# A change to a kernel

A Trainium2 kernel in raw Bass. Each change is traced through the code before it is run; then its result is given, and at the end why.

## The inputs

The reference program's inputs, by name, type and shape:

~~~text
L0_attn_x: float32 [4, 1024, 128]
L0_attn_in_proj_w: float32 [128, 512]
L0_attn_in_proj_b: float32 [512]
L0_attn_conv_w: float32 [256, 1, 4]
L0_attn_conv_b: float32 [256]
L0_attn_x_proj_w: float32 [256, 288]
L0_attn_x_proj_b: float32 [288]
L0_attn_dt_proj_w: float32 [16, 256]
L0_attn_dt_proj_b: float32 [256]
L0_attn_D: float32 [256]
L0_attn_out_proj_w: float32 [256, 128]
L0_attn_out_proj_b: float32 [128]
L0_ffn_Wg: float32 [128, 8]
L0_ffn_bg: float32 [8]
L0_ffn_Wt: float32 [128, 1]
L0_ffn_bt: float32 [1]
L0_ffn_W1: float32 [8, 128, 512]
L0_ffn_b1: float32 [8, 512]
L0_ffn_W2: float32 [8, 512, 128]
L0_ffn_b2: float32 [8, 128]
L0_c: float32 [4, 128]
L0_wmod: float32 [128, 768]
L1_attn_qkv_w: float32 [384, 128]
L1_attn_out_w: float32 [128, 128]
L1_ffn_wqkv: float32 [2, 128, 1536]
L1_ffn_q_scale: float32 [2, 64]
L1_ffn_k_scale: float32 [2, 64]
L1_ffn_wo: float32 [2, 512, 128]
L1_ffn_ln_g: float32 [2, 128]
L1_ffn_ln_b: float32 [2, 128]
L1_ffn_w1: float32 [2, 128, 682]
L1_ffn_b1: float32 [2, 682]
L1_ffn_w2: float32 [2, 341, 128]
L1_ffn_b2: float32 [2, 128]
L1_c: float32 [4, 128]
L1_wmod: float32 [128, 768]
~~~

## The kernel

This version passes the check below. Parts that the changes do not touch are left out, as marked.

~~~python
from contextlib import ExitStack
import numpy as np
import concourse.bass as bass
from concourse import mybir
ALU = mybir.AluOpType
ACT = mybir.ActivationFunctionType
F32 = mybir.dt.float32
F16 = mybir.dt.float16
F32R = mybir.dt.float32r
AX_X = mybir.AxisListType.X
P = 128
NB = 4
L = 1024
T = NB * L
TILE = 512
PAIRS = T // (2 * TILE)
XCW = L + 4
NS = 16
EPS = 1e-5
LN_EXP = "natural_log_exp_and_others"
# ... lines 21 to 30 left out
    def sb(self, name, shape, dt=F32):
        return self.stack.enter_context(self.nc.sbuf_tensor(self.prefix + name, shape, dt))
    def ps(self, name, shape, dt=F32):
        return self.stack.enter_context(self.nc.psum_tensor(self.prefix + name, shape, dt))
    def sem(self, name):
        self.sems.append(self.nc.alloc_semaphore(name=self.prefix + name))
        return self.sems[-1]
def cols(t, n=TILE):
    return bass.ds(t * n, n)
# ... lines 40 to 43 left out
def product(nc, out, w, x, start, stop):
    for n, (i, j) in enumerate(((0, 0), (0, 1), (1, 0))):
        last = nc.tensor.matmul(out, w[i].bitcast(F32R), x[j].bitcast(F32R), start=start and n == 0, stop=stop and n == 2)
    return last
def split_parts(nc, tag, arrays, loaded=None, n_loads=0):
# ... lines 49 to 58 left out
            def _(dve):
                if loaded is not None:
                    dve.wait_ge(loaded, n_loads)
                n = 0
                for (full, hi, lo), (full2, hi2, _lo2) in pieces():
                    upper(nc.vector, hi2, full2).then_inc(hi_done, 1)
                    upper(nc.vector, hi, full).then_inc(hi_done, 1)
                    n += 2
                    dve.wait_ge(hi_done, n)
                    lower(nc.vector, lo, full, hi).then_inc(lo_done, 1)
            @block.gpsimd
            def _(pool):
                n = 0
                for _first, (full2, hi2, lo2) in pieces():
                    pool.wait_ge(hi_done, n + 1)
                    n += 2
                    lower(nc.gpsimd, lo2, full2, hi2).then_inc(lo_done, 1)
def modulation(nc, tag, cT, wmod, loaded, n_loads, mod):
    with PhaseMemory(nc, tag) as m:
# ... lines 78 to 85 left out
        step = m.sem("step")
        with nc.Block() as block:
            @block.scalar
            def _(act):
                act.wait_ge(loaded, n_loads)
                nc.scalar.activation(silu_c[:, :], cT[:, :], ACT.Silu).then_inc(silu_done, 1)
            @block.tensor
            def _(pe):
                pe.wait_ge(silu_done, 1)
                for j in range(6):
                    last = nc.tensor.matmul(acc[:, j, :], wmod[:, j * P:(j + 1) * P], silu_c[:, :], start=True, stop=True)
                last.then_inc(mm_done, 1)
            @block.vector
            def _(dve):
# ... lines 100 to 103 left out
                nc.vector.tensor_scalar(mod[:, 1::3, :], raw[:, 1::3, :], 1.0, None, ALU.add).then_inc(step, 1)
                nc.vector.tensor_scalar(sign[:, :, :], raw[:, 2::3, :], 0.0, 2.0, ALU.is_ge, ALU.mult).then_inc(step, 1)
                nc.vector.scalar_tensor_tensor(out=size[:, :, :], in0=raw[:, 2::3, :], scalar=-1.0, in1=raw[:, 2::3, :],
                                               op0=ALU.mult, op1=ALU.max).then_inc(step, 1)
# ... lines 108 to 110 left out
                nc.vector.scalar_tensor_tensor(out=mod[:, 2::3, :], in0=sign[:, :, :], scalar=-1.0, in1=size2[:, :, :],
                                               op0=ALU.add, op1=ALU.mult).then_inc(step, 1)
def layernorm(nc, tag, x, h, center, mean, eps_col, scale, shift, beside=None):
    NT = T // TILE
    with PhaseMemory(nc, tag) as m:
# ... lines 116 to 130 left out
        with nc.Block() as block:
# ... lines 132 to 147 left out
            def _(act):
                nc.scalar.preload_act_table_set(LN_EXP)
# ... lines 150 to 156 left out
                for t in range(NT):
# ... lines 158 to 160 left out
                    nc.scalar.activation(lnv[:, t % 2, :], var[:, t % 2, :], ACT.Ln, bias=eps_col).then_inc(ln_done, 1)
# ... lines 162 to 166 left out
                    nc.scalar.activation(rstd[:, t % 2, :], lnv[:, t % 2, :], ACT.Exp, scale=-0.5).then_inc(rstd_done, 1)
            @block.vector
            def _(dve):
                for t in range(NT):
                    b = t * TILE // L
                    dve.wait_ge(rstd_done, t + 1)
                    if t >= 2:
                        dve.wait_ge(h_done, t - 1)
                    nc.vector.tensor_tensor(xn[:, t % 2, :], cen[:, t % 4, :], rstd[:, t % 2, :], ALU.mult).then_inc(xn_done, 1)
                    dve.wait_ge(xn_done, t + 1)
                    nc.vector.tensor_scalar(h[:, tile(t)], xn[:, t % 2, :], scale[:, b:b + 1], shift[:, b:b + 1],
                                            ALU.mult, ALU.add).then_inc(h_done, 1)
            if beside is not None:
# ... lines 180 to 196 stand in the diff
        silu_done = m.sem("silu_done")
        xp_done = m.sem("xp_done")
# ... lines 199 to 211 stand in the diff
                def in_proj(t):
                    for k in range(4):
                        pe.wait_ge(xc_done, 4 * t + k + 1)
                        nc.tensor.matmul(p_in[:, k, :], W["in_w"][:, k * P:(k + 1) * P], h[:, cols(t)],
                                         start=True, stop=True).then_inc(in_done, 1)
                def x_proj(t, j):
                    for k in range(3):
                        out = p_xp[0:32, 0, :] if k == 0 else p_xp[:, k, :]
# ... lines 220 to 233 stand in the diff
                def step(t, two_on, one_on, j):
                    if two_on is not None:
                        in_proj(t + 2)
                    x_proj(t, j)
                in_proj(0)
                in_proj(1)
                steps(nc.tensor, step)
            @block.scalar
            def _(act):
                def leave_in(t, b, half):
# ... lines 244 to 250 stand in the diff
                                                 bias=W["in_b"][:, k:k + 1]).then_inc(xc_done, 1)
                def silu_conv(t, j):
                    for c in range(2):
                        act.wait_ge(conv_step, 8 * t + 8 + c)
# ... lines 255 to 260 stand in the diff
                def step(t, two_on, one_on, j):
                    if two_on is not None:
# ... lines 263 to 268 stand in the diff
                steps(nc.scalar, step)
            @block.vector
            def _(dve):
                def conv(t, p, half):
                    dve.wait_ge(xc_done, 4 * t + 4 + 2)
# ... lines 274 to 292 stand in the diff
                    dve.wait_ge(dt_done, 2 * t + 2)
                    dve.wait_ge(B_out[j], 8 * t - 8 * j + 16)
                    nc.vector.tensor_scalar(dsB[:, j, :], p_xp[0:32, 0, :], W["dsB_b"], None, ALU.add).then_inc(xp_out, 1)
                    for c in range(2):
# ... lines 297 to 349 stand in the diff
        st_done = m.sem("st_done")
        sum_done = m.sem("sum_done")
        y_done = m.sem("y_done")
        o_done = m.sem("o_done")
        add_done = m.sem("add_done")
        units = [(q, c, q * NG + i, i) for q in range(CH) for c in range(2) for i in range(NG)]
        def place(b, k):
            return U * b + k + b - (1 if k <= PROJECT_AFTER and b > 0 else 0)
        def place_out(b):
            return place(b + 1, PROJECT_AFTER) + 1 if b < NB - 1 else place(b, U - 1) + 1
        outs = {place_out(b): b for b in range(NB)}
        scans = {place(b, k): U * b + k for b in range(NB) for k in range(U)}
        def wait_ring(eng, at):
            if at - ND in outs:
                eng.wait_ge(add_done, outs[at - ND] + 1)
            elif at >= ND:
                eng.wait_ge(st_done, scans[at - ND] + 1)
# ... lines 367 to 372 stand in the diff
                        if n >= 2:
                            sp.wait_ge(inp_done, 8 * (n - 1))
                        sp.dma_start(Bb[:, q % 2, :, :], B_dram[q * NG:(q + 1) * NG, b * L:(b + 1) * L].partition_broadcast(P)
# ... lines 376 to 440 stand in the diff
                    nc.vector.tensor_scalar(diag_D[:, c, :], ident, W["D"][:, c:c + 1], None, ALU.mult).then_inc(init_done, 1)
                nc.vector.tensor_scalar(gate_b[:, :], mod[:, 2, :], W["out_b"], None, ALU.mult).then_inc(init_done, 1)
                def gated(b, c):
                    dve.wait_ge(sum_done, U * b + 28 + 4 * c)
                    nc.vector.tensor_tensor(zs[:, c, b * L:(b + 1) * L], p_y[:, c, :, :].rearrange("q a n -> q (a n)"),
                                            zs[:, c, b * L:(b + 1) * L], ALU.mult).then_inc(y_done, 1)
                def add_output(b):
# ... lines 448 to 450 left out
                    nc.vector.scalar_tensor_tensor(out=xt, in0=ring[place_out(b) % ND][:, :], scalar=mod[:, 2, b:b + 1], in1=xt,
                                                   op0=ALU.mult, op1=ALU.add).then_inc(add_done, 1)
                for b in range(NB):
                    for k in range(U):
                        at = U * b + k
                        dve.wait_ge(dec_done, at + 1)
                        dve.wait_ge(inp_done, at + 1)
                        if at >= NT:
                            dve.wait_ge(sum_done, at - NT + 1)
                        nc.vector.tensor_tensor_scan(st[:, at % NT, :], ring[place(b, k) % ND][:, :], inp[:, at % NI, :], 0.0,
                                                     ALU.mult, ALU.add).then_inc(st_done, 1)
# ... lines 462 to 468 left out
                add_output(NB - 1)
            @block.tensor
            def _(pe):
                def project(b):
                    pe.wait_ge(y_done, 2 * b + 2)
# ... lines 474 to 484 stand in the diff
                        if n == 0:
                            if b > 0:
                                pe.wait_ge(y_done, 2 * b + c - 1)
                            for a in range(2):
                                nc.tensor.matmul(p_y[:, c, a, :], diag_D[:, c, :],
                                                 u[:, c, b * L + a * TILE:b * L + (a + 1) * TILE], start=True, stop=False)
                        pe.wait_ge(st_done, at + 1)
                        for a in range(2):
                            last = nc.tensor.matmul(p_y[:, c, a, :], ident, st[:, at % NT, a * TILE:(a + 1) * TILE],
                                                    start=False, stop=n == NS - 1)
                        last.then_inc(sum_done, 1)
# ... lines 496 to 498 left out
def moe_gate(nc, tag, h, gate_w, gate_b, ident, w_dram, to_split, weights_loaded, n_loads):
    E, NT = 8, T // P
    with PhaseMemory(nc, tag) as m:
# ... lines 502 to 510 left out
        w = m.sb("w", [P, PAIRS, E, NT // PAIRS])
        wT = m.sb("wT", [64, PAIRS, P])
        p_lg = m.ps("p_lg", [P, 2, 512])
        p_wT = m.ps("p_wT", [64, PAIRS, P])
# ... lines 515 to 517 left out
        step = m.sem("step")
# ... lines 519 to 524 left out
        with nc.Block() as block:
            @block.scalar
            def _(act):
                with nc.scalar.Fori(0, PAIRS) as p:
                    for j in range(2):
                        act.wait_ge(lg_mm, 2 * p + j + 1)
                        nc.scalar.activation(hs[:, j, :], h[:, cols(2 * p + j)], ACT.Copy).then_inc(hs_done, 1)
                act.wait_ge(step, 2)
                nc.scalar.activation(ex[:, :, :], gate[:, :, :], ACT.Exp).then_inc(exp_done, 1)
                nc.scalar.activation(ez[:, :], lg[:, :, E], ACT.Exp, scale=-1.0).then_inc(exp_done, 1)
            @block.tensor
            def _(pe):
                nc.tensor.sem_inc(lg_mm, 2)
                with nc.tensor.Fori(0, PAIRS) as p:
                    for j in range(2):
                        pe.wait_ge(hs_done, 2 * p + j + 1)
                        pe.wait_ge(lg_done, 2 * p + j + 1)
                        for q in range(4):
                            last = nc.tensor.matmul(p_lg[:, j, q * 16:q * 16 + E + 1], hs[:, j, q * P:(q + 1) * P],
                                                    gate_w, start=True, stop=True)
                        last.then_inc(lg_mm, 1)
                pe.wait_ge(step, 12)
                for p in range(PAIRS):
                    last = nc.tensor.transpose(p_wT[:, p, :], w[:, p, :, :].rearrange("q e t -> q (e t)"), ident)
                last.then_inc(wT_mm, 1)
            @block.vector
            def _(dve):
                nc.vector.sem_inc(lg_done, 2)
# ... lines 553 to 555 left out
                with nc.vector.Fori(0, PAIRS) as p:
# ... lines 557 to 596 left out
            def _(pool):
                for n, (full, hi, lo) in enumerate(to_split):
                    pool.wait_ge(hi_done, n + 1)
                    lower(nc.gpsimd, lo, full, hi).then_inc(lo_done, 1)
            @block.sync
            def _(sp):
                sp.wait_ge(wT_done, 3)
                sp.dma_start(w_dram.rearrange("p (e t) k -> (e t) p k", e=E), wT[:, :, :]).then_inc(stored, 16)
                sp.wait_ge(stored, 16)
def moe(nc, tag, x, h, w1, b1, w2, b2, w_dram, mod):
    E, K = 8, 4
    NT = T // TILE
    U = NT * E
    ON_ACT = (1, 3)
    H_AT = 3
    with PhaseMemory(nc, tag) as m:
# ... lines 613 to 640 left out
        with nc.Block() as block:
            @block.sync
            def _(sp):
                for t in range(NT):
                    p, j = divmod(t, 2)
                    if t >= 2:
                        sp.wait_ge(mul_done, E * (t - 1))
                        sp.wait_ge(b_done, t - 1)
                    src = w_dram[p:p + 1, :, :].rearrange("p (e t) k -> (p e) (t k)", e=E)[:, j * TILE:(j + 1) * TILE]
                    sp.dma_start(wb[:, j, :, :], src.partition_broadcast(P)).then_inc(w_in[j], 16)
                    sp.dma_start(wT[:, j, :], src).then_inc(w_in[j], 16)
            @block.tensor
            def _(pe):
# ... lines 654 to 666 left out
                def down(n):
# ... lines 668 to 676 left out
                    for i in range(K):
                        pe.wait_ge(lo_done, K * n + i + 1)
                        last = product(nc, p_dn[:, n % 2, :], [z[:, e, i, :] for z in w2],
# ... lines 680 to 687 left out
            def _(act):
                nc.scalar.preload_act_table(ACT.Gelu_apprx_tanh)
                for n in range(U):
                    e = n % E
                    for i in range(K):
                        bias = b1[:, e * K + i:e * K + i + 1]
# ... lines 694 to 697 left out
                        if i in ON_ACT:
                            if n >= 2:
                                act.wait_ge(dn_done, n - 1)
                            nc.scalar.activation(hid_hi[:, n % 2, i, :].bitcast(F32R), p_up[:, i, :], ACT.Gelu_apprx_tanh,
                                                 bias=bias).then_inc(hi_act_done, 1)
# ... lines 703 to 755 left out
QT = P
# ... lines 757 to 775 left out
def rope_qkv(nc, tag, h, qkv_w, rope, qs, k_first, v, vgc, blk, parts, filled, loads, clears):
    NT = T // TILE
    with PhaseMemory(nc, tag) as m:
# ... lines 779 to 803 left out
        with nc.Block() as block:
            @block.tensor
            def _(pe):
                for t in range(NT):
# ... lines 808 to 814 left out
                    for a in range(4):
                        last = nc.tensor.matmul(p_v[:, a, :], h[:, t * TILE + a * P:t * TILE + (a + 1) * P],
# ... lines 817 to 893 left out
def band_attention(nc, tag, qs, k_first, v, vgc, blk, head_mask, cm, ident, qx, kst, parts, q_in, k_in, oT):
    W2 = 2 * QT
    RT, RP = 3, 6
# ... lines 897 to 1209 left out
            def _(pe):
                with nc.tensor.Fori(0, PAIRS) as p:
                    for j in range(2):
                        pe.wait_ge(x_done, 2 * p + j + 1)
                        nc.tensor.matmul(p_o[:, j, :], w, oT[:, cols(2 * p + j)],
                                         start=True, stop=True).then_inc(mm_done, 1)
            @block.vector
            def _(dve):
                nc.vector.sem_inc(x_done, 2)
                with nc.vector.Fori(0, PAIRS) as p:
                    for j in range(2):
                        dve.wait_ge(mm_done, 2 * p + j + 1)
                        xt = x[:, cols(2 * p + j)]
                        nc.vector.scalar_tensor_tensor(out=xt, in0=p_o[:, j, :], scalar=mod_gate(p), in1=xt, op0=ALU.mult,
                                                       op1=ALU.add).then_inc(x_done, 1)
HF = 8
DF = 64
WIN = 64
# ... lines 1228 to 1232 left out
KW = 2 * WIN
# ... lines 1234 to 1240 left out
            def _(act):
                for b in range(NB):
                    lo = b * L
                    nc.scalar.activation(sh[0:64, lo:lo + L], y[0:64, lo:lo + L], ACT.Copy).then_inc(done, 1)
            @block.vector
            def _(dve):
                for b in range(NB):
                    lo = b * L
                    nc.vector.memset(sh[64:P, lo:lo + 1], 0.0).then_inc(zero, 1)
                    nc.vector.tensor_copy(sh[64:P, lo + 1:lo + L], y[64:P, lo:lo + L - 1]).then_inc(done, 1)
def local_attention(nc, tag, W, y, sh, tables, dc, ident, masks, norm_bias, ln_bias):
    NU = 16
    NI = L // QT
    NK = NU // 2
    NH2 = 2 * NI
    RP = 3
    blocks, zsel, sel8 = dc[:, 0:P], dc[:, P:P + 32], dc[:, P + 32:P + 40]
    with PhaseMemory(nc, tag) as m:
# ... lines 1259 to 1317 left out
        with nc.Block() as block:
            @block.sync
            def _(sp):
                for b in range(NB):
                    for j in range(2):
                        t0, t1 = 4 * j, min(4 * j + 4, NI - 1)
                        sp.wait_ge(v_done, NI * b + 4 * j + 4)
                        if b > 0:
                            sp.wait_ge(av_done, NH2 * (b - 1) + 2 * min(4 * j + 5, NI))
                        if b == 0 and j == 0:
                            sp.wait_ge(init, 2)
                        sp.dma_start(v_mid[WIN:P, t0:t0 + 4, :], v[0:WIN, t0:t0 + 4, :]).then_inc(mid_in[j], 16)
                        sp.dma_start(v_mid[0:WIN, t0 + 1:t1 + 1, :], v[WIN:P, t0:t1, :]).then_inc(mid_in[j], 16)
# ... lines 1331 to 1481 left out
            def _(act):
# ... lines 1483 to 1527 left out
                def exponential(H, c):
# ... lines 1529 to 1534 left out
                    nc.scalar.activation(pr[:, H % RP, c, :], ms[:, H % 2, c, :], ACT.Exp, bias=nb[:, H % 2, c:c + 1],
                                         scale=rnq[:, i, 4 * hf + c:4 * hf + c + 1], accum_out=den[:, H % 2, c:c + 1]
# ... lines 1537 to 1584 left out
            def _(dve):
# ... lines 1586 to 1594 left out
                def rotate(u):
# ... lines 1596 to 1602 left out
                    for a in (1, 0):
                        if a == 0:
                            dve.wait_ge(sq_done, u + 1)
                        last = nc.vector.scalar_tensor_tensor(
# ... lines 1607 to 1610 left out
                def scale(ku):
# ... lines 1612 to 1637 left out
                def bias(H):
# ... lines 1639 to 1697 left out
            def _(pool):
                def add(u):
# ... lines 1700 to 1702 left out
                    if z == 0:
                        if n == 0 and b > 0:
                            pool.wait_ge(s_done, NH2 * b)
                        dst = q[:, r, j * TILE:(j + 1) * TILE]
                    else:
                        if u // 2 >= 4:
                            pool.wait_ge(k_done, u // 2 - 3)
                        dst = tsum[:, u // 2 % 4, :]
# ... lines 1711 to 1724 left out
def feed_forward(nc, tag, W, y, sh, center, mean, eps_col):
    NT = T // TILE
    HW = (P, P, HR)
    with PhaseMemory(nc, tag) as m:
# ... lines 1729 to 1757 left out
        with nc.Block() as block:
            @block.tensor
            def _(pe):
# ... lines 1761 to 1767 left out
                def up(t, j, r):
                    n = (3 * j + r) % 2
                    pe.wait_ge(hm_done, 3 * t + r + 1)
                    for a in range(2):
                        last = nc.tensor.matmul(p_u[0:HW[r], 2 * n + a, :],
# ... lines 1773 to 1803 left out
            def _(act):
# ... lines 1805 to 1808 left out
                def inverse_deviation(t, j):
# ... lines 1810 to 1815 left out
                    nc.scalar.activation(rstd[:, j, :], lnv[:, :], ACT.Exp, scale=-0.5).then_inc(rstd_done, 1)
                def step(t, j, ahead):
                    for r in range(3):
                        n = (3 * j + r) % 2
                        act.wait_ge(up_mm, 3 * t + r + 5)
                        act.wait_ge(hm_done, 3 * t + r + 1)
                        nc.scalar.activation(gg[0:HW[r], n, :], p_u[0:HW[r], 2 * n + 1, :], ACT.Gelu,
                                             bias=W["b1"][0:HW[r], 3 + r:4 + r]).then_inc(gelu_done, 1)
                    if ahead >= 2:
                        inverse_deviation(t + 2, j)
                    if ahead >= 3:
                        square(t + 3, 1 - j)
                nc.scalar.sem_inc(sq_done, 2)
                nc.scalar.sem_inc(ln_done, 1)
                nc.scalar.sem_inc(rstd_done, 2)
# ... lines 1831 to 1837 left out
            def _(dve):
                def normalise(t, j):
                    dve.wait_ge(rstd_done, t + 3)
                    dve.wait_ge(fh_done, t + 1)
                    nc.vector.tensor_tensor(xn[:, :], p_c[:, j, :], rstd[:, j, :], ALU.mult).then_inc(xn_done, 1)
                    dve.wait_ge(xn_done, t + 3)
                    dve.wait_ge(up_mm, 3 * t + 1)
                    nc.vector.tensor_scalar(fh[:, j, :], xn[:, :], W["ln"][:, 0:1], W["ln"][:, 1:2],
                                            ALU.mult, ALU.add).then_inc(fh_done, 1)
                def step(t, j, ahead):
                    for r in range(3):
# ... lines 1849 to 1851 left out
                        nc.vector.scalar_tensor_tensor(out=hm[0:HW[r], r, :], in0=p_u[0:HW[r], 2 * n, :],
                                                       scalar=W["b1"][0:HW[r], r:r + 1], in1=gg[0:HW[r], n, :],
                                                       op0=ALU.add, op1=ALU.mult).then_inc(hm_done, 1)
                    dve.wait_ge(down_mm, 3 * t + 6)
                    nc.vector.scalar_tensor_tensor(out=y[:, cols(t)], in0=p_d[:, :], scalar=W["ln"][:, 2:3],
                                                   in1=y[:, cols(t)], op0=ALU.add, op1=ALU.add).then_inc(y_done, 1)
                    if ahead >= 2:
                        normalise(t + 2, j)
                nc.vector.sem_inc(xn_done, 2)
                nc.vector.sem_inc(fh_done, 1)
                nc.vector.sem_inc(hm_done, 2)
                nc.vector.sem_inc(y_done, 1)
# ... lines 1864 to 1866 left out
def add_gated(nc, tag, x, y, gate, out):
    with PhaseMemory(nc, tag) as m:
        done = m.sem("done")
        written = m.sem("written")
        with nc.Block() as block:
            @block.vector
            def _(dve):
                for b in range(NB):
                    xb = x[:, b * L:(b + 1) * L]
                    nc.vector.scalar_tensor_tensor(out=xb, in0=y[:, b * L:(b + 1) * L], scalar=gate[:, b:b + 1], in1=xb,
                                                   op0=ALU.mult, op1=ALU.add).then_inc(done, 1)
            @block.sync
            def _(sp):
                for b in range(NB):
                    sp.wait_ge(done, b + 1)
                    sp.dma_start(out[:, b * L:(b + 1) * L], x[:, b * L:(b + 1) * L]).then_inc(written, 16)
                sp.wait_ge(written, 16 * NB)
def wait_for(nc, loaded, n):
    with nc.Block() as block:
        @block.sync
        def _(sp):
            sp.wait_ge(loaded, n)
def load_weights(nc, mem, vecs0, d):
# ... lines 1890 to 1896 stand in the diff
        def _(sp):
# ... lines 1898 to 1906 stand in the diff
    }
def build(nc, d, out):
    with PhaseMemory(nc, "k_") as g:
        consts = g.sb("consts", [P, 3 * P])
        vecs0 = g.sb("vecs0", [P, 28])
        eps_col = g.sb("eps_col", [P, 1])
        one_col = g.sb("one_col", [P, 1])
        norm_bias = g.sb("norm_bias", [P, 1])
        ln_bias = g.sb("ln_bias", [P, 1])
        mod0 = g.sb("mod0", [P, 6, NB])
        mod1 = g.sb("mod1", [P, 6, NB])
        x = g.sb("x", [P, T])
        constants_set = g.sem("constants_set")
        x_loaded = g.sem("x_loaded")
        with PhaseMemory(nc, "s_") as st:
            cT = [st.sb(f"cT{n}", [P, NB]) for n in range(2)]
            wmod = [st.sb(f"wmod{n}", [P, 6 * P]) for n in range(2)]
            mod_loaded = [st.sem(f"mod_loaded{n}") for n in range(2)]
            with nc.Block() as block:
                @block.sync
                def _(sp):
                    for n in range(2):
                        sp.dma_start(cT[n][:, :], d[f"c{n}T"]).then_inc(mod_loaded[n], 16)
                        sp.dma_start(wmod[n][:, :], d[f"wmod{n}"]).then_inc(mod_loaded[n], 16)
                    sp.dma_start(consts[:, :], d["consts"]).then_inc(x_loaded, 16)
                    sp.dma_start(vecs0[:, :], d["vecs0"]).then_inc(x_loaded, 16)
                    sp.dma_start(x[:, :], d["xT"]).then_inc(x_loaded, 16)
                @block.vector
                def _(dve):
                    nc.vector.memset(eps_col[:, :], EPS).then_inc(constants_set, 1)
                    nc.vector.memset(one_col[:, :], 1.0).then_inc(constants_set, 1)
                    nc.vector.memset(norm_bias[:, :], 0.5 * float(np.log(LN_SCALE))).then_inc(constants_set, 1)
                    nc.vector.memset(ln_bias[:, :], LN_BIAS).then_inc(constants_set, 1)
            for n, mod in enumerate((mod0, mod1)):
                modulation(nc, f"m{n}_", cT[n], wmod[n], mod_loaded[n], 32, mod)
        center, mean, ident = (consts[:, n * P:(n + 1) * P] for n in range(3))
        with PhaseMemory(nc, "a_") as a:
# ... lines 1944 to 1958 stand in the diff
            gw = b.sb("gw", [P, 9 + 9 + 32])
            b2 = b.sb("b2", [8, P])
            h = b.sb("h", [P, T])
            w_dram = nc.dram_tensor("w_scratch", [PAIRS, 64, P], F32, kind="Internal").ap()
            moe_loaded = b.sem("moe_loaded")
            gate_loaded = b.sem("gate_loaded")
            with PhaseMemory(nc, "bw_") as bw:
# ... lines 1966 to 1969 left out
                    def _(sp):
                        sp.dma_start(gw[:, :], d["gate"]).then_inc(gate_loaded, 16)
                        sp.dma_start(w1_full[:, :, :], d["W1"]).then_inc(moe_loaded, 16)
                        sp.dma_start(w2_full[:, :, :, :], d["W2"]).then_inc(moe_loaded, 16)
                        sp.dma_start(b2[:, :], d["b2"]).then_inc(moe_loaded, 16)
                        sp.wait_ge(gate_loaded, 16)
                layernorm(nc, "ln2_", x, h, center, mean, eps_col[:, :], mod0[:, 4, :], mod0[:, 3, :])
                moe_gate(nc, "mg_", h, gw[:, 0:9], gw[:, 9:18], ident, w_dram,
                         [tuple(a[:, :, :].rearrange("q a b -> q (a b)") for a in (w1_full, *w1)),
                          tuple(a[:, :, :, :].rearrange("q a b c -> q (a b c)") for a in (w2_full, *w2))], moe_loaded, 48)
            moe(nc, "mo_", x, h, w1, gw[:, 18:50], w2, b2[:, :], w_dram, mod0)
        with PhaseMemory(nc, "c_") as c:
            qs = c.sb("qs", [P, T])
# ... lines 1983 to 1987 left out
            out_w = c.sb("out_w", [P, P])
            cc = c.sb("cc", [P, HB + P])
            cm = c.sb("cm", [P, 4 * QT + 2 * QT])
            parts = nc.dram_tensor("qk_scratch", [2, HB, ROWS, T], F32, kind="Internal").ap()
# ... lines 1992 to 2014 left out
            with PhaseMemory(nc, "ch_") as ch:
                h = ch.sb("h", [P, T])
                qkv_w = ch.sb("qkv_w", [P, 5 * P])
                rope = ch.sb("rope", [P, 4, L])
                with nc.Block() as block:
                    @block.sync
                    def _(sp):
                        for dst, name in ((qkv_w[:, :], "qkv_w"), (rope[:, :, :], "rope"), (cm[:, :], "cm"),
                                          (out_w[:, :], "out_w1"), (cc[:, :], "cc")):
                            sp.dma_start(dst, d[name]).then_inc(c_loaded, 16)
                        for r in range(2):
                            sp.dma_start(parts[r, :, 0:2, :], d["fill"][r:r + 1, :, :].to_broadcast([HB, 2, T])
                                         ).then_inc(filled, 16)
# ... lines 2028 to 2031 left out
            band_attention(nc, "ba_", qs, k_first, v, vgc, blk, cc[:, 0:HB], cm, ident, qx, kst, parts, q_in, k_in, qs)
            out_project(nc, "op_", x, qs, out_w[:, :], lambda p: mod1[:, 2, bass.ds(p, 1)])
        with PhaseMemory(nc, "d_") as dd:
# ... lines 2035 to 2045 left out
            W = [{"qk": qk_w, "v": [w[:, :] for w in v_w], "wo": wo_w, "w1": w1_w, "w2": w2_w,
# ... lines 2047 to 2053 left out
                    def _(sp):
                        for dst, name in arrays:
                            sp.dma_start(dst, d[name]).then_inc(loaded, 16)
# ... lines 2057 to 2086 left out
def layout(i):
# ... lines 2088 to 2130 left out
    half = np.arange(0, DF, 2, dtype=f)
# ... lines 2132 to 2136 left out
    scale = (base[None, :] ** ((tok - L // 2) / f(WIN // 2))[:, None]).astype(f)
    scale = np.concatenate([scale, scale], -1)
# ... lines 2139 to 2214 left out
~~~

## The check

Each version is built for the chip and then run in the instruction-level simulator with its race detector on. The run must end, and the outputs must be finite and agree with the reference within bounds. A version can fail by a data race, a semaphore race, a deadlock, NaN or inf, wrong values, a read of memory that it has not written, or a refusal by the build. The simulator fills memory that was never written with NaN and refuses most reads of bytes that still belong to an earlier tile.

## Change 1, to the kernel above

~~~diff
--- before.py
+++ after.py
@@ -180,17 +180,19 @@
                 @block.gpsimd
                 def _(pool):
                     beside()
-def mamba_inputs(nc, tag, W, h, u, delta, zs, B_dram):
+def mamba_inputs(nc, tag, W, h, u, delta, w, zs, B_dram, one_col):
     NT = T // TILE
     with PhaseMemory(nc, tag) as m:
-        xc = m.sb("xc", [P, 2, NB * XCW])
+        xc = m.sb("xc", [P, 2, 2 * XCW])
         cv = m.sb("cv", [P, 2, TILE])
         cv2 = m.sb("cv2", [P, 2, TILE])
         xcs = m.sb("xcs", [P, 2, 2, TILE])
+        soft = m.sb("soft", [P, 2, TILE])
         dsB = m.sb("dsB", [32, 2, TILE])
         p_in = m.ps("p_in", [P, 4, 512])
         p_xp = m.ps("p_xp", [P, 3, 512])
         p_dt = m.ps("p_dt", [P, 512])
+        dt_bank = (p_dt[:, :], p_xp[:, 0, :])
         in_done = m.sem("in_done")
         xc_done = m.sem("xc_done")
         conv_step = m.sem("conv_step")
@@ -199,13 +201,13 @@
         xp_out = m.sem("xp_out")
         dt_done = m.sem("dt_done")
         dt_out = m.sem("dt_out")
+        soft_done = m.sem("soft_done")
+        sum_out = m.sem("sum_out")
+        w_out = m.sem("w_out")
         B_out = [m.sem(f"B_out{j}") for j in range(2)]
         def steps(eng, step):
-            with eng.Fori(0, PAIRS - 1) as p:
-                step(2 * p, (p + 1, 0), (p, 1), 0)
-                step(2 * p + 1, (p + 1, 1), (p + 1, 0), 1)
-            step(NT - 2, None, (NB - 1, 1), 0)
-            step(NT - 1, None, None, 1)
+            for t in range(NT):
+                step(t, divmod(t + 2, 2) if t + 2 < NT else None, divmod(t + 1, 2) if t + 1 < NT else None, t % 2)
         with nc.Block() as block:
             @block.tensor
             def _(pe):
@@ -220,14 +222,15 @@
                         lo, hi = (0, 32) if k == 0 else (32 + (k - 1) * P, 32 + k * P)
                         pe.wait_ge(silu_done, 2 * t + 4)
                         pe.wait_ge(xp_out, 3 * t + k + 1)
+                        if k == 0:
+                            pe.wait_ge(dt_out, 4 * t)
                         for c in range(2):
                             last = nc.tensor.matmul(out, W["xp_w"][:, c, lo:hi], xcs[:, j, c, :],
                                                     start=c == 0, stop=c == 1)
                         last.then_inc(xp_done, 1)
                     for c in range(2):
                         pe.wait_ge(xp_out, 3 * t + 4)
-                        pe.wait_ge(dt_out, 2 * t + c + 1)
-                        nc.tensor.matmul(p_dt[:, :], W["dt_w"][:, c * P:(c + 1) * P], dsB[0:16, j, :],
+                        nc.tensor.matmul(dt_bank[c], W["dt_w"][:, c * P:(c + 1) * P], dsB[0:16, j, :],
                                          start=True, stop=True).then_inc(dt_done, 1)
                 nc.tensor.sem_inc(xp_done, 6)
                 nc.tensor.sem_inc(dt_done, 4)
@@ -244,7 +247,10 @@
                     for k in range(4):
                         act.wait_ge(in_done, 4 * t + k + 1)
                         if k < 2:
-                            nc.scalar.activation(xc[:, k, bass.ds(b * XCW + 3 + half * TILE, TILE)], p_in[:, k, :],
+                            if b >= 2:
+                                act.wait_ge(conv_step, 16 * (b - 2) + 17)
+                            at = b % 2 * XCW + 3 + half * TILE
+                            nc.scalar.activation(xc[:, k, at:at + TILE], p_in[:, k, :],
                                                  ACT.Identity, bias=W["in_b"][:, k:k + 1]).then_inc(xc_done, 1)
                         else:
                             nc.scalar.activation(zs[:, k - 2, cols(t)], p_in[:, k, :], ACT.Silu,
@@ -255,6 +261,21 @@
                         act.wait_ge(xp_done, 3 * t + 3)
                         nc.scalar.activation(xcs[:, j, c, :], cv[:, c, :], ACT.Silu,
                                              bias=W["conv_b"][:, c:c + 1]).then_inc(silu_done, 1)
+                def positive(t):
+                    if t > 0:
+                        act.wait_ge(w_out, t)
+                    for c in range(2):
+                        act.wait_ge(dt_done, 2 * t + c + 5)
+                        nc.scalar.activation(soft[:, c, :], dt_bank[c], ACT.Abs, bias=W["dt_b"][:, c:c + 1]).then_inc(dt_out, 1)
+                        nc.scalar.activation(delta[:, c, cols(t)], dt_bank[c], ACT.Relu, bias=W["dt_b"][:, c:c + 1]
+                                             ).then_inc(dt_out, 1)
+                    nc.scalar.preload_act_table_set(LN_EXP)
+                    act.wait_ge(dt_out, 4 * t + 4)
+                    nc.scalar.activation(soft[:, :, :], soft[:, :, :], ACT.Exp, scale=-1.0).then_inc(soft_done, 1)
+                    act.wait_ge(soft_done, 2 * t + 1)
+                    nc.scalar.activation(soft[:, :, :], soft[:, :, :], ACT.Ln, bias=one_col).then_inc(soft_done, 1)
+                    if t + 1 < NT:
+                        nc.scalar.preload_act_table(ACT.Silu)
                 nc.scalar.sem_inc(xc_done, 4)
                 nc.scalar.sem_inc(silu_done, 2)
                 nc.scalar.preload_act_table(ACT.Silu)
@@ -263,6 +284,7 @@
                         leave_in(t + 2, *two_on)
                     if one_on is not None:
                         silu_conv(t + 1, 1 - j)
+                    positive(t)
                 leave_in(0, 0, 0)
                 leave_in(1, 0, 1)
                 silu_conv(0, 0)
@@ -274,19 +296,20 @@
                     for k in range(4):
                         for c in range(2):
                             n = 8 * t + 1 + 2 * k + c
-                            src = xc[:, c, bass.ds(p * XCW + half * TILE + k, TILE)]
-                            w = W["conv_w"][:, c, k:k + 1]
+                            at = p % 2 * XCW + half * TILE + k
+                            src = xc[:, c, at:at + TILE]
+                            tap = W["conv_w"][:, c, k:k + 1]
                             dst = (cv2 if k % 2 == 0 else cv)[:, c, :]
                             if k == 0:
                                 if c == 0:
                                     dve.wait_ge(conv_step, n)
-                                nc.vector.tensor_scalar(dst, src, w, None, ALU.mult).then_inc(conv_step, 1)
+                                nc.vector.tensor_scalar(dst, src, tap, None, ALU.mult).then_inc(conv_step, 1)
                             else:
                                 dve.wait_ge(conv_step, n - 1)
                                 if k == 1:
                                     dve.wait_ge(silu_done, 2 * t + c + 1)
                                 prev = (cv if k % 2 == 0 else cv2)[:, c, :]
-                                nc.vector.scalar_tensor_tensor(out=dst, in0=src, scalar=w, in1=prev, op0=ALU.mult,
+                                nc.vector.scalar_tensor_tensor(out=dst, in0=src, scalar=tap, in1=prev, op0=ALU.mult,
                                                                op1=ALU.add).then_inc(conv_step, 1)
                 def leave_xp(t, j):
                     dve.wait_ge(xp_done, 3 * t + 7)
@@ -297,53 +320,52 @@
                         dve.wait_ge(xp_done, 3 * t + 8 + c)
                         nc.vector.tensor_scalar(u[:, c, cols(t)], p_xp[:, 1 + c, :], W["u_b"][:, c:c + 1], None,
                                                 ALU.add).then_inc(xp_out, 1)
-                    for c in range(2):
-                        dve.wait_ge(dt_done, 2 * t + c + 5)
-                        nc.vector.tensor_scalar(delta[:, c, cols(t)], p_dt[:, :], W["dt_b"][:, c:c + 1], None,
-                                                ALU.add).then_inc(dt_out, 1)
                 nc.vector.sem_inc(xp_out, 3)
-                nc.vector.sem_inc(dt_out, 1)
-                nc.vector.memset(xc[:, :, :].rearrange("q c (b w) -> q c b w", b=NB)[:, :, :, 0:3], 0.0).then_inc(conv_step, 1)
+                nc.vector.memset(xc[:, :, :].rearrange("q c (b w) -> q c b w", b=2)[:, :, :, 0:3], 0.0).then_inc(conv_step, 1)
                 def step(t, two_on, one_on, j):
                     if one_on is not None:
                         conv(t + 1, *one_on)
                     leave_xp(t, j)
                 conv(0, 0, 0)
                 steps(nc.vector, step)
+            @block.gpsimd
+            def _(pool):
+                for t in range(NT):
+                    pool.wait_ge(soft_done, 2 * t + 2)
+                    nc.gpsimd.tensor_tensor(delta[:, :, cols(t)], delta[:, :, cols(t)], soft[:, :, :], ALU.add).then_inc(sum_out, 1)
+                    pool.wait_ge(sum_out, t + 1)
+                    pool.wait_ge(xp_out, 3 * t + 6)
+                    nc.gpsimd.tensor_tensor(w[:, :, cols(t)], u[:, :, cols(t)], delta[:, :, cols(t)], ALU.mult).then_inc(w_out, 1)
             @block.sync
             def _(sp):
                 for j in range(2):
                     nc.sync.sem_inc(B_out[j], 16)
-                with nc.sync.Fori(0, PAIRS) as p:
+                for p in range(PAIRS):
                     for j in range(2):
                         sp.wait_ge(xp_out, 3 * (2 * p + j) + 4)
                         sp.dma_start(B_dram[:, cols(2 * p + j)], dsB[16:32, j, :]).then_inc(B_out[j], 16)
                 for j in range(2):
                     sp.wait_ge(B_out[j], 16 * (PAIRS + 1))
-def mamba_scan(nc, tag, W, x, u, delta, zs, B_dram, ident, one_col, mod):
+def mamba_scan(nc, tag, W, x, u, delta, w, zs, B_dram, ident, mod):
     NG = 4
     CH = NS // NG
     ND = 2
-    NI = 4
+    NI = 3
     NT = 2
     U = 2 * NS
     PROJECT_AFTER = 7
     with PhaseMemory(nc, tag) as m:
-        w = m.sb("w", [P, 2, L])
-        soft = m.sb("soft", [P, L])
-        relu = m.sb("relu", [P, L])
         Bb = m.sb("Bb", [P, 2, NG, L])
         inp = m.sb("inp", [P, NI, L])
         st = m.sb("st", [P, NT, L])
+        out_w = m.sb("out_w", [P, 2, P])
         diag_D = m.sb("diag_D", [P, 2, P])
         gate_b = m.sb("gate_b", [P, NB])
         p_y = m.ps("p_y", [P, 2, 2, 512])
         ring = [m.ps(f"ring{n}", [P, L]) for n in range(ND)]
         B_in = [m.sem(f"B_in{k}") for k in range(2)]
+        out_w_in = m.sem("out_w_in")
         init_done = m.sem("init_done")
-        w_done = m.sem("w_done")
-        soft_step = m.sem("soft_step")
-        delta_done = m.sem("delta_done")
         xb_done = m.sem("xb_done")
         dec_done = m.sem("dec_done")
         inp_done = m.sem("inp_done")
@@ -367,6 +389,7 @@
         with nc.Block() as block:
             @block.sync
             def _(sp):
+                sp.dma_start(out_w[:, :, :], W["out_w"]).then_inc(out_w_in, 16)
                 for b in range(NB):
                     for q in range(CH):
                         n = CH * b + q
@@ -376,65 +399,25 @@
                                      ).then_inc(B_in[q % 2], 16)
             @block.scalar
             def _(act):
-                def positive(b, c, step):
-                    n = 4 * (2 * b + c)
-                    v = delta[:, c, b * L:(b + 1) * L]
-                    if step == 0:
-                        if n > 0:
-                            act.wait_ge(delta_done, 2 * b + c)
-                        nc.scalar.activation(soft[:, :], v, ACT.Abs).then_inc(soft_step, 1)
-                    if step == 1:
-                        nc.scalar.activation(relu[:, :], v, ACT.Relu).then_inc(soft_step, 1)
-                    if step == 2:
-                        act.wait_ge(soft_step, n + 1)
-                        nc.scalar.activation(soft[:, :], soft[:, :], ACT.Exp, scale=-1.0).then_inc(soft_step, 1)
-                    if step == 3:
-                        act.wait_ge(soft_step, n + 3)
-                        nc.scalar.activation(soft[:, :], soft[:, :], ACT.Ln, bias=one_col).then_inc(soft_step, 1)
                 nc.scalar.preload_act_table_set(LN_EXP)
-                for c in range(2):
-                    for step in range(4):
-                        positive(0, c, step)
                 for b in range(NB):
                     for k, (q, c, n, i) in enumerate(units):
-                        if q == 0 and i == 0:
-                            act.wait_ge(delta_done, 2 * b + c + 1)
                         wait_ring(act, place(b, k))
                         nc.scalar.activation(ring[place(b, k) % ND][:, :], delta[:, c, b * L:(b + 1) * L], ACT.Exp,
                                              scale=-float(n + 1)).then_inc(dec_done, 1)
-                        if 6 <= k < 22 and k % 2 == 0 and b + 1 < NB:
-                            positive(b + 1, (k - 6) // 8, (k - 6) // 2 % 4)
                         if k == 23:
                             act.wait_ge(init_done, 3)
                             nc.scalar.activation(x[:, b * L:(b + 1) * L], x[:, b * L:(b + 1) * L], ACT.Identity,
                                                  bias=gate_b[:, b:b + 1]).then_inc(xb_done, 1)
             @block.gpsimd
             def _(pool):
-                def add_positive(b, c):
-                    pool.wait_ge(soft_step, 4 * (2 * b + c) + 4)
-                    nc.gpsimd.tensor_tensor(delta[:, c, b * L:(b + 1) * L], soft[:, :], relu[:, :], ALU.add).then_inc(delta_done, 1)
-                def factor(b, c):
-                    pool.wait_ge(delta_done, 2 * b + c + 1)
-                    if b > 0:
-                        pool.wait_ge(inp_done, U * (b - 1) + 28 + 4 * c)
-                    nc.gpsimd.tensor_tensor(w[:, c, :], u[:, c, b * L:(b + 1) * L], delta[:, c, b * L:(b + 1) * L],
-                                            ALU.mult).then_inc(w_done, 1)
-                for c in range(2):
-                    add_positive(0, c)
-                    factor(0, c)
                 for b in range(NB):
                     for k, (q, c, n, i) in enumerate(units):
                         at = U * b + k
                         pool.wait_ge(B_in[q % 2], 32 * b + 16 * (q // 2) + 16)
-                        pool.wait_ge(w_done, 2 * b + c + 1)
                         if at >= NI:
                             pool.wait_ge(st_done, at - NI + 1)
-                        nc.gpsimd.tensor_tensor(inp[:, at % NI, :], w[:, c, :], Bb[:, q % 2, i, :], ALU.mult).then_inc(inp_done, 1)
-                        if b + 1 < NB:
-                            if k in (13, 21):
-                                add_positive(b + 1, k // 8 - 1)
-                            if k in (27, 31):
-                                factor(b + 1, k // 4 - 6)
+                        nc.gpsimd.tensor_tensor(inp[:, at % NI, :], w[:, c, b * L:(b + 1) * L], Bb[:, q % 2, i, :], ALU.mult).then_inc(inp_done, 1)
             @block.vector
             def _(dve):
                 for c in range(2):
@@ -474,11 +457,12 @@
                     wait_ring(pe, place_out(b))
                     for a in range(2):
                         for c in range(2):
-                            last = nc.tensor.matmul(ring[place_out(b) % ND][:, a * TILE:(a + 1) * TILE], W["out_w"][:, c, :],
+                            last = nc.tensor.matmul(ring[place_out(b) % ND][:, a * TILE:(a + 1) * TILE], out_w[:, c, :],
                                                     zs[:, c, b * L + a * TILE:b * L + (a + 1) * TILE],
                                                     start=c == 0, stop=c == 1)
                     last.then_inc(o_done, 1)
                 pe.wait_ge(init_done, 2)
+                pe.wait_ge(out_w_in, 16)
                 for b in range(NB):
                     for k, (q, c, n, i) in enumerate(units):
                         at = U * b + k
@@ -1890,7 +1874,6 @@
     in_w = mem.sb("in_w", [P, 4 * P])
     xp_w = mem.sb("xp_w", [P, 2, 2 * NS + 2 * P])
     dt_w = mem.sb("dt_w", [NS, 2 * P])
-    out_w = mem.sb("out_w", [P, 2, P])
     loaded = mem.sem("w_loaded")
     with nc.Block() as block:
         @block.sync
@@ -1898,9 +1881,8 @@
             sp.dma_start(in_w[:, :], d["in_w"]).then_inc(loaded, 16)
             sp.dma_start(xp_w[:, :, :], d["xp_w"]).then_inc(loaded, 16)
             sp.dma_start(dt_w[:, :], d["dt_w"]).then_inc(loaded, 16)
-            sp.dma_start(out_w[:, :, :], d["out_w"]).then_inc(loaded, 16)
     return loaded, {
-        "in_w": in_w, "xp_w": xp_w, "dt_w": dt_w, "out_w": out_w,
+        "in_w": in_w, "xp_w": xp_w, "dt_w": dt_w, "out_w": d["out_w"],
         "in_b": vecs0[:, 0:4], "conv_w": vecs0[:, 4:12].rearrange("q (c k) -> q c k", c=2), "conv_b": vecs0[:, 12:14],
         "dsB_b": vecs0[0:32, 14:15], "u_b": vecs0[:, 15:17], "dt_b": vecs0[:, 17:19], "D": vecs0[:, 19:21],
         "out_b": vecs0[:, 21:22],
@@ -1944,15 +1926,16 @@
             w_loaded, W = load_weights(nc, a, vecs0, d)
             u = a.sb("u", [P, 2, T])
             delta = a.sb("delta", [P, 2, T])
+            w = a.sb("w", [P, 2, T])
             zs = a.sb("zs", [P, 2, T])
             B_dram = nc.dram_tensor("B_scratch", [NS, T], F32, kind="Internal").ap()
             with PhaseMemory(nc, "ah_") as ah:
                 h = ah.sb("h", [P, T])
                 wait_for(nc, x_loaded, 48)
                 layernorm(nc, "ln1_", x, h, center, mean, eps_col[:, :], mod0[:, 1, :], mod0[:, 0, :])
-                wait_for(nc, w_loaded, 64)
-                mamba_inputs(nc, "mi_", W, h, u, delta, zs, B_dram)
-            mamba_scan(nc, "ms_", W, x, u, delta, zs, B_dram, ident, one_col[:, :], mod0)
+                wait_for(nc, w_loaded, 48)
+                mamba_inputs(nc, "mi_", W, h, u, delta, w, zs, B_dram, one_col[:, :])
+            mamba_scan(nc, "ms_", W, x, u, delta, w, zs, B_dram, ident, mod0)
         with PhaseMemory(nc, "b_") as b:
             w1 = [b.sb(f"w1_{z}", [P, 8, 4 * P]) for z in ("hi", "lo")]
             w2 = [b.sb(f"w2_{z}", [P, 8, 4, P]) for z in ("hi", "lo")]
~~~

### Trace

1. Hunks in order.
- `mamba_inputs` gains `w`, `one_col`. `xc` shrinks to two batch slots; `soft` is new; `dt_bank` puts the second dt product in `p_xp` bank 0. Semaphores `soft_done`, `sum_out`, `w_out` are new, and `steps` is unrolled.
- `x_proj`: wait `dt_out >= 4*t` before k == 0; dt products go to `dt_bank[c]`.
- `leave_in`: slot `b % 2`, new wait on `conv_step`.
- ACT gains `positive(t)`: Abs, Relu, Exp, Ln and table loads.
- DVE: `at` indexing, `tap`, delta writes removed, initial `dt_out` increment removed, memset with b=2.
- Pool: softplus sum and `w`. SP: plain loop.
- `mamba_scan`: softplus, `factor` and their semaphores removed, NI=3, full-length `w`, own `out_w` with `out_w_in`.
- `load_weights` and `build`: three loads, wait 48, `w` of [P, 2, T].

2. Does it fit? Bytes per partition.
- Outer: 1536 + 112 + 16 + 192 + 16384 = 18240. Weights: in_w 2048 + xp_w 2304 + dt_w 1024 = 5376. Four [P, 2, T] arrays: 131072. Sum: 154688.
- Inputs phase adds h 16384, xc 16448, cv 4096, cv2 4096, xcs 8192, soft 4096, dsB 4096: 212096.
- Scan phase adds Bb 32768, inp 12288, st 8192, out_w 1024, diag_D 1024, gate_b 16: 210000.
- The Trainium skill's SBUF page gives about 208 KiB usable, 212992. The margin is a few hundred bytes; rounding the few small tensors up to 32 bytes costs 128. It fits, though lines 21 to 30 are left out. Layernorm's buffers are left out too, so its sum cannot be formed. PSUM stays 4 + 3 + 1 banks.

3. Can the shared bank `p_xp[:, 0, :]` collide? Its order for step t is: PE k=0 write, DVE read into dsB, PE dt c=1 write, ACT Abs and Relu reads, PE k=0 of t+1.
- DVE starts `xp_out` at 3, so its dsB read of t makes 3t+4, which PE awaits before the dt products.
- ACT awaits `dt_done` 2t+c+5; PE's initial 4 plus 2t+c+1 is that value.
- `dt_out` rises 4 per step from zero. PE's k=0 of t=1 awaits 4, of t=3 awaits 12, of t=7 awaits 28: every ACT read of the preceding step. At t=0 it awaits 0, already true.
- The same wait protects `p_dt`, since its product follows k=0 on PE. DVE's reads of banks 1 and 2 are in other banks. `pe.wait_ge(dt_out, 4 * t)` closes bank 0.
- The accumulating k=0 group ends with c=1 before the dt product starts, so `start=True` there clears no open group.

4. Can the two-slot `xc` be overwritten early? DVE's memset makes `conv_step` 1 and each tile adds 8. After batch 0's two tiles it is 17. ACT's write for b=2 awaits 17; for b=3 it awaits 33, after tiles 2 and 3. Half 1 reads columns 512 to 1026, and a slot has 1028. Writes begin at column 3, so the zeros at 0 to 2 survive. The memset view has 2 * 1028 = 2056 columns, the new width. The final conv read of batch b-2 is covered by the count.

5. Does that wait close a cycle? ACT step 2 runs `leave_in(4)` awaiting conv(1), done in DVE step 0. ACT step 4 runs `leave_in(6)` awaiting conv(3), in DVE step 2. That conv needs `leave_in(3)` and `silu_conv(2)`, both ACT step 1, and DVE's leave_xp(1). The latter needs x_proj(1), whose `dt_out >= 4` comes from ACT step 0. No edge points back to ACT step 4.

6. Does `positive(t)` deadlock behind PE? It awaits PE's x_proj(t). PE step t first runs in_proj(t+2), needing `leave_in(t+1)` from ACT step t-1 to free p_in. x_proj(t) needs `silu_conv(t)` from ACT step t-1 and positive(t-1). Its dt products need DVE's leave_xp(t), after conv(t+1), whose inputs are `leave_in(t+1)` and the silu read of cv for t, again ACT step t-1. On ACT, silu_conv(t+1) precedes positive(t) and needs conv(t+1) plus `xp_done` 3(t+1)+3 = 3t+6, which is x_proj(t-1). At t=7 no in_proj or silu runs. The chain always goes back a step.

7. soft and delta. Abs of t>0 awaits `w_out` t, so Pool's sum of t-1 has read soft. Exp awaits `dt_out` 4t+4, hence both Abs and Relu complete. Ln awaits `soft_done` 2t+1, Pool awaits 2t+2; first trip 1 and 2, last trip 15 and 16. Pool adds in place to delta, awaits its own `sum_out`, then `xp_out` 3t+6: 3 + 3t + 3, both u halves written. Pool touches only SBUF. `soft_done` has ACT as sole incrementer; `sum_out` and `w_out` only Pool, `dt_out` only ACT.

8. Are values right? ACTIVATE adds the bias before the function, so Relu(v+b) + Ln(1 + Exp(-Abs(v+b))) is softplus. The skill's ScalarE page lists relu and abs in every table set. LN_EXP is loaded for Exp and Ln, and Silu is reloaded when t+1 < NT, before the next `leave_in`. `one_col` is memset in the earlier constants block. `tap` removes a clash with the array `w`.

9. dsB and its DMA. DVE awaits `dt_done` 2t+2, meaning the products of t-2, and `B_out[j]` 8t-8j+16: 16 at t=0, 32 at t=2, 64 at t=6. Those are one initial 16 plus one DMA per earlier use of the slot. The last SP wait of 80 covers all four DMAs per slot.

10. Scan. With NI=3, Pool at unit 3 awaits `st_done` 1, the reader of slot 0; at unit 127 it awaits 125, the scan of unit 124, same slot 1. Bb reuse still rests on `inp_done` 8*(n-1). Removed waits on `w_done` and `delta_done`: both arrays are finished in the previous phase, whose `Block` ends first. Nothing in the new block waits on Pool's last `w_out`. The passing scan likewise read DVE's and ACT's unfenced delta and zs across that boundary, which shows only that the block end orders compute engines; it is the assumption here.

11. `out_w` is written by SP's first DMA; PE awaits `out_w_in` 16, one full DMA, before any project. `W["out_w"]` is the same DRAM array that filled the old buffer. Three weight loads reach 48, the awaited value.

12. No fault closes. The riskiest new access is PE's dt write and k=0 rewrite of `p_xp` bank 0, closed by `pe.wait_ge(dt_out, 4 * t)` with `pe.wait_ge(xp_out, 3 * t + 4)`. The remaining doubt is the SBUF margin of a few hundred bytes and the unseen block boundary. The forecast is a pass.

Verdict before the run: it passes the check (chance of passing: 86 in 100).

### Result

The version passed the check. It also gave the right result on a Trainium2 chip.

## Why change 1 passed

A near version deadlocked:

~~~text
DeadlockException: Deadlock detected!
simulate(): machine quiescent with 20 timeline(s) still parked — deadlock:
  Core 0: PE waits for ACT, ACT waits for PE.
  The program has branches, so an instruction said to be still to come may never run.
  Core 0: PE is stuck at I-454 (Matmult, kernel.py:225): mi_dt_out (Sem110) is 0 and must be >= 1. ACT I-678 (Activation, kernel.py:267) would 
~~~

From that version to this one (the hunks that bear on the fault; 15 others are left out):

~~~diff
--- before.py
+++ after.py
@@ -221,5 +224,5 @@
                         pe.wait_ge(xp_out, 3 * t + k + 1)
                         if k == 0:
-                            pe.wait_ge(dt_out, 2 * t + 1)
+                            pe.wait_ge(dt_out, 4 * t)
                         for c in range(2):
                             last = nc.tensor.matmul(out, W["xp_w"][:, c, lo:hi], xcs[:, j, c, :],
@@ -262,9 +263,16 @@
                                              bias=W["conv_b"][:, c:c + 1]).then_inc(silu_done, 1)
                 def positive(t):
-                    nc.scalar.preload_act_table(ACT.Softplus)
+                    if t > 0:
+                        act.wait_ge(w_out, t)
                     for c in range(2):
                         act.wait_ge(dt_done, 2 * t + c + 5)
-                        nc.scalar.activation(delta[:, c, cols(t)], dt_bank[c], ACT.Softplus, bias=W["dt_b"][:, c:c + 1]
+                        nc.scalar.activation(soft[:, c, :], dt_bank[c], ACT.Abs, bias=W["dt_b"][:, c:c + 1]).then_inc(dt_out, 1)
+                        nc.scalar.activation(delta[:, c, cols(t)], dt_bank[c], ACT.Relu, bias=W["dt_b"][:, c:c + 1]
                                              ).then_inc(dt_out, 1)
+                    nc.scalar.preload_act_table_set(LN_EXP)
+                    act.wait_ge(dt_out, 4 * t + 4)
+                    nc.scalar.activation(soft[:, :, :], soft[:, :, :], ACT.Exp, scale=-1.0).then_inc(soft_done, 1)
+                    act.wait_ge(soft_done, 2 * t + 1)
+                    nc.scalar.activation(soft[:, :, :], soft[:, :, :], ACT.Ln, bias=one_col).then_inc(soft_done, 1)
                     if t + 1 < NT:
                         nc.scalar.preload_act_table(ACT.Silu)
~~~

The riskiest place is PSUM bank 0 of `p_xp`: `dt_bank[1]` puts the second dt product there, so x_proj(t+1)'s k == 0 product must not overwrite it before ACT reads it.

The guard is `pe.wait_ge(dt_out, 4 * t)`. `positive` adds four to `dt_out` per tile (Abs and Relu for two c), and no initial increment remains. Before tile t the count can reach 4t, so the wait asks for every read of the earlier tiles and nothing from its own. It is 0 at t = 0 and 28 at t = 7. In the other direction, `pe.wait_ge(xp_out, 3 * t + 4)` holds the dt products until DVE has copied bank 0 into `dsB`.

The near version waited for `2 * t + 1`, while its Softplus activations added two per tile. Before tile t's own dt products the earlier tiles can have given only 2t, so the first trip already asked for one too many. The message says so: `mi_dt_out` "is 0 and must be >= 1" at Matmult I-454. ACT I-678 is at line 267, which by the hunk's numbering is the Softplus activation; on the first tile it waits for `dt_done` 5. PE starts that count at 4 and raises it only after the blocked matmul.

The deciding rule comes from the code: a wait ahead of a tile's product may count only releases that do not depend on that product. The older kernel's extra 1 was covered by `nc.vector.sem_inc(dt_out, 1)`.

The trace in hindsight. The forecast was right. Step 3 decided it: it counted `dt_out` from zero, four per step, and found the waits 0, 4, 12 and 28 equal to all earlier ACT reads. Steps 5 and 6 supplied the absence of a cycle.

The SBUF totals recount to 212096 and 210000 bytes, leaving a few hundred in the inputs phase.

The result settles two doubts for this build and simulator: the space fits, and the reads of `w` and `delta` in the scan raised no race although no wait there names Pool's last `w_out`. Step 10 assumed that the block end orders them. Step 2 depended on left-out lines 21 to 30 and could not form layernorm's sum.

To carry over. When an engine change alters how many increments a tile gives or drops a semaphore's starting credit, recompute the wait at the first tile and check that it needs only releases from earlier tiles, yet all of those that still read the shared bank.
